# A change to a kernel

A Trainium2 kernel in Tile. Each change is traced through the code before it is run; then its result is given, and at the end why.

## The inputs

The reference program's inputs, by name, type and shape:

~~~text
x: float32 [8, 512, 512]
ctx_1024: float32 [8, 77, 512]
L0_xattn_Wq: float32 [512, 512]
L0_xattn_bq: float32 [512]
L0_xattn_Wk: float32 [512, 512]
L0_xattn_bk: float32 [512]
L0_xattn_Wv: float32 [512, 512]
L0_xattn_bv: float32 [512]
L0_xattn_Wo: float32 [512, 512]
L0_xattn_bo: float32 [512]
L0_ffn_ln1_weight: float32 [512]
L0_ffn_ln1_bias: float32 [512]
L0_ffn_ln2_weight: float32 [512]
L0_ffn_ln2_bias: float32 [512]
L0_ffn_qkv_weight: float32 [768, 512]
L0_ffn_proj_weight: float32 [512, 512]
L0_ffn_router_weight: float32 [512, 8]
L0_ffn_moe_w1: float32 [8, 512, 1024]
L0_ffn_moe_w2: float32 [8, 1024, 512]
~~~

## The kernel

This version passes the check below. Parts that the changes do not touch are left out, as marked.

~~~python
from contextlib import ExitStack
import concourse.bass as bass
import concourse.tile as tile
from concourse import mybir
from concourse._compat import with_exitstack
from concourse.masks import make_identity
F32 = mybir.dt.float32
FR = mybir.dt.float32r
I32 = mybir.dt.int32
AF = mybir.ActivationFunctionType
ALU = mybir.AluOpType
AX = mybir.AxisListType
PSUM = bass.MemoryType.PSUM
DRAM = bass.MemoryType.DRAM
P = 128
D = 512
C = D // P
S = 8
L = 512
NB = L // P
NT = S * NB
SK = 77
HPC = 4
HK = HPC * SK
KCH = 103
KOFF = (0, 103, 205)
G = 4
QKV = 768
QH = QKV // 2
LAGS = dict(ao=2, z=-1, cross=-5, z2=6, q=-1, sc=0, so=2, route=6, log=6, pl=7, s0=8, s1=8, at=1, n1=-5, n2=2, nz=-2, nz2=5, load=-6, soon=2, from_=25, per=2, tight=0, t0=30)
E = 8
F = 1024
FC = F // P
CAP = 1280
J = CAP // P
EPS = 1e-5
SCALE = 32.0 ** -0.5
NEG = -1.0e30
ZW = D + E
@with_exitstack
# ... lines 41 to 45 left out
):
    nc = tc.nc
    v, act, gp, pe = nc.vector, nc.scalar, nc.gpsimd, nc.tensor
    const = ctx.enter_context(tc.tile_pool(name="const", bufs=1))
    dram = ctx.enter_context(tc.tile_pool(name="dram", bufs=1, space=DRAM))
    zbuf = dram.tile([S * L, ZW], F32, name="zbuf")
    xbbuf = dram.tile([S * L, D], F32, name="xbbuf")
    obuf = dram.tile([S, P, C, 2, L], F32, name="obuf")
    vbuf = dram.tile([S, SK, 2, D], F32, name="vbuf")
    ident = const.tile([P, P], F32, name="ident")
    make_identity(nc, ident)
    ones_f = const.tile([P, P], F32, name="ones_f")
    gp.memset(ones_f, 1.0)
    ones = const.tile([P, P], FR, name="ones")
    v.tensor_copy(ones, ones_f)
    before_f = const.tile([P, P], F32, name="before_f")
# ... lines 62 to 65 left out
    before = const.tile([P, P], FR, name="before")
    v.tensor_copy(before, before_f)
    mhalf = const.tile([P, 2, NB], F32, name="mhalf")
    gp.memset(mhalf, -0.5)
    vecs = []
    def vec(ap, name):
        t = const.tile([P, C], F32, name=name)
        vecs.append((t, ap))
        return t
    bq_s, bk_s = vec(bq, "bq_s"), vec(bk, "bk_s")
    l1w, l1b = vec(ln1w, "l1w"), vec(ln1b, "l1b")
    l2w, l2b = vec(ln2w, "l2w"), vec(ln2b, "l2b")
    gidx = const.tile([P, E * J], I32, name="gidx")
    sidx = const.tile([P, E * J], I32, name="sidx")
    cnt = const.tile([P, E], I32, name="cnt")
    def passes(out, hi_l, lo_l, hi_r, lo_r, first, last, pin=False):
        ins = pe.matmul(out, hi_l, hi_r, start=first, stop=False)
        if pin:
            tc.keep_in_program_order(ins)
        pe.matmul(out, hi_l, lo_r, start=False, stop=False)
        pe.matmul(out, lo_l, hi_r, start=False, stop=last)
    def split(hi, lo, src, hi_eng, lo_eng):
        (hi_eng.copy if hi_eng is act else hi_eng.tensor_copy)(hi, src)
        lo_eng.tensor_tensor(lo, src, hi, ALU.subtract)
    def minus_mean_r(pool, mv, r):
        t = pool.tile(list(r.shape), F32, name="nmr")
        gp.tensor_tensor(t, mv[:, :, 0:1].rearrange("p t o -> p (t o)"), r, ALU.mult)
        gp.tensor_scalar(t, t, -1.0, None, ALU.mult)
        return t
    def load_weight(raws, hi, lo, w, n, tag="raw"):
        for c in range(C):
            raw = raws.tile([P, QKV], F32, name="raw", tag=tag)
            nc.sync.dma_start(out=raw[:, 0:n], in_=w[c * P : (c + 1) * P, :])
            split(hi[:, c, :], lo[:, c, :], raw[:, 0:n], act, v)
    with ExitStack() as st1:
        px = st1.enter_context(tc.tile_pool(name="a_x", bufs=2))
        pxt = st1.enter_context(tc.tile_pool(name="a_xt", bufs=2))
        pwq = st1.enter_context(tc.tile_pool(name="a_wq", bufs=1))
        pkt = st1.enter_context(tc.tile_pool(name="a_kt", bufs=1))
        pd0 = st1.enter_context(tc.tile_pool(name="a_d0", bufs=1))
        wts = st1.enter_context(tc.tile_pool(name="a_w", bufs=1))
        ps_t = st1.enter_context(tc.tile_pool(name="a_ps_t", bufs=2, space=PSUM))
        wq_h = pwq.tile([P, C, D], FR, name="wq_h")
        wq_l = pwq.tile([P, C, D], FR, name="wq_l")
        identr = wts.tile([P, P], FR, name="identr")
        v.tensor_copy(identr, ident)
        cmask_f = wts.tile([P, HPC, SK], F32, name="cmask_f")
        gp.memset(cmask_f, 0.0)
# ... lines 114 to 117 left out
        cmask = wts.tile([P, HK], FR, name="cmask")
        v.tensor_copy(cmask, cmask_f.rearrange("p j k -> p (j k)"))
        bo_s = pkt.tile([P, D], F32, name="bo_s")
        kT = pkt.tile([P, C, S * SK], F32, name="kT")
        kdiag = [
            p.tile([P, 2, C, HPC, SK], FR, name=f"kdiag{i}") for i, p in enumerate((pd0, wts))
        ]
        vdiag = [
            p.tile([KCH, 2, 3, C, P], FR, name=f"vdiag{i}") for i, p in enumerate((pd0, wts))
        ]
        for t in kdiag:
            gp.memset(t.bitcast(F32), 0.0)
        for t in vdiag:
            gp.memset(t.bitcast(F32), 0.0)
        xs, xTs, qs, pTs, scs = {}, {}, {}, {}, {}
        def load_x(s):
            x4 = px.tile([P, NB, D], F32, name="x4")
            nc.sync.dma_start(
                out=x4, in_=x[s * L : (s + 1) * L, :].rearrange("(t p) d -> p t d", p=P)
            )
            xs[s] = [x4]
        def stats_x(s, t):
            if t == 0:
                xs[s].append(px.tile([P, NB, 2], F32, name="mv"))
            st = px.tile([P, 6], F32, name="st")
            v.bn_stats(st, xs[s][0][:, t, :])
            v.bn_aggr(xs[s][1][:, t, :], st)
        def norm_x(s):
            mv = xs[s].pop()
            r = px.tile([P, NB], F32, name="r")
            gp.tensor_scalar(r, mv[:, :, 1:2].rearrange("p t o -> p (t o)"), EPS, None, ALU.add)
            gp.tensor_tensor(r, r, mhalf[:, 0, :], ALU.pow)
            xs[s] += [r, minus_mean_r(px, mv, r)]
            xTs[s] = pxt.tile([P, 2, C, L], FR, name="xT")
        def transpose_x(s, t):
            x4, r, nmr = xs[s]
            xn = px.tile([P, D], F32, name="xn")
            gp.tensor_scalar(
                xn, x4[:, t, :], r[:, t : t + 1], nmr[:, t : t + 1], ALU.mult, ALU.add
            )
            tps = ps_t.tile([P, C, P], F32, name="tp")
            for c in range(C):
                pe.transpose(tps[:, c, :], xn[:, c * P : (c + 1) * P], ident)
            ts = slice(t * P, (t + 1) * P)
            split(xTs[s][:, 0, :, ts], xTs[s][:, 1, :, ts], tps, act, v)
            gp.tensor_tensor(x4[:, t, :], x4[:, t, :], bo_s, ALU.add)
            if t == NB - 1:
                nc.sync.dma_start(
                    out=xbbuf[s * L : (s + 1) * L, :].rearrange("(t p) d -> p t d", p=P), in_=x4
                )
        with ExitStack() as st0:
            kp = st0.enter_context(tc.tile_pool(name="k_w", bufs=1))
            kr = st0.enter_context(tc.tile_pool(name="k_r", bufs=4))
            kv2 = st0.enter_context(tc.tile_pool(name="k_v", bufs=2))
            ps_k = st0.enter_context(tc.tile_pool(name="k_ps", bufs=2, space=PSUM))
            ps_v = st0.enter_context(tc.tile_pool(name="k_psv", bufs=2, space=PSUM))
            wk_h = kp.tile([P, C, D], FR, name="wk_h")
            wk_l = kp.tile([P, C, D], FR, name="wk_l")
            ct_h = kp.tile([P, C, S * SK], FR, name="ct_h")
            ct_l = kp.tile([P, C, S * SK], FR, name="ct_l")
            wv_h = kp.tile([P, C, D], FR, name="wv_h")
            wv_l = kp.tile([P, C, D], FR, name="wv_l")
            def take(hi, lo, src, n, c):
                raw = kr.tile([P, S * SK], F32, name="raw")
                nc.sync.dma_start(out=raw[:, 0:n], in_=src[c * P : (c + 1) * P, :])
                split(hi[:, c, :], lo[:, c, :], raw[:, 0:n], act, v)
            for c in range(C):
                take(ct_h, ct_l, ctxT, S * SK, c)
# ... lines 186 to 190 left out
            bv_s = kp.tile([P, D], F32, name="bv_s")
            nc.sync.dma_start(out=bv_s, in_=bv.partition_broadcast(P))
            nc.sync.dma_start(out=bo_s, in_=bo.partition_broadcast(P))
            load_x(0)
            for c in range(C):
                take(wq_h, wq_l, Wq, D, c)
            load_x(1)
            for m2 in range(C // 2):
                ms = (2 * m2, 2 * m2 + 1)
                kps = {m: ps_k.tile([P, 2, 512], F32, name="kps") for m in ms}
                for c in range(C):
                    for m in ms:
                        ws = slice(m * P, (m + 1) * P)
                        for h in range(2):
                            cols = slice(h * HK, (h + 1) * HK)
                            passes(
                                kps[m][:, h, 0:HK], wk_h[:, c, ws], wk_l[:, c, ws],
                                ct_h[:, c, cols], ct_l[:, c, cols], c == 0, c == C - 1,
                            )
# ... lines 210 to 214 left out
            for s in range(S):
                vps = ps_v.tile([SK, D], F32, name="vps")
                ks = slice(s * SK, (s + 1) * SK)
                for c in range(C):
                    passes(
# ... lines 220 to 222 left out
                raw = kr.tile([P, S * SK], F32, name="raw")
                vf = raw[:SK, 0:D]
                v.tensor_tensor(vf, vps, bv_s[:SK, :], ALU.add)
                vr = kv2.tile([SK, 2, D], FR, name="vr")
                split(vr[:, 0, :], vr[:, 1, :], vf, act, gp)
                nc.sync.dma_start(out=vbuf[s], in_=vr.bitcast(F32))
        p5, p4, p2, p3 = (
            st1.enter_context(tc.tile_pool(name=f"a_{n}", bufs=n, reuse_waits="tile"))
            for n in (5, 4, 2, 3)
        )
        ps_s = st1.enter_context(tc.tile_pool(name="a_ps_s", bufs=2, space=PSUM, reuse_waits="tile"))
        ps_m = st1.enter_context(tc.tile_pool(name="a_ps_m", bufs=2, space=PSUM, reuse_waits="tile"))
        def keys(s, j):
            kd = kdiag[s % 2]
            rows = slice(32 * j, 32 * j + 32)
            split(
                kd[rows, 0, :, j, :], kd[rows, 1, :, j, :],
                kT[rows, :, s * SK : (s + 1) * SK], act, gp,
            )
        def values(s):
            vd = vdiag[s % 2]
            for i in range(3):
                for j in range(HPC):
                    own = max(KOFF[i], i * KCH)
                    a, b = max(own, j * SK), min(KOFF[i] + KCH, (j + 1) * SK)
                    if a < b:
                        for hl in range(2):
                            nc.sync.dma_start(
                                out=vd[a - KOFF[i] : b - KOFF[i], hl, i, :, 32 * j : 32 * j + 32]
                                .bitcast(F32),
                                in_=vbuf[s, a - j * SK : b - j * SK, hl, :].rearrange(
                                    "k (c d) -> k c d", c=C
                                )[:, :, 32 * j : 32 * j + 32],
                            )
        def queries(s, m):
            qps = ps_m.tile([P, L], F32, name="mm")
            ws = slice(m * P, (m + 1) * P)
            for c in range(C):
                passes(
                    qps, wq_h[:, c, ws], wq_l[:, c, ws], xTs[s][:, 0, c, :], xTs[s][:, 1, c, :],
                    c == 0, c == C - 1,
                )
            q = p5.tile([P, 2, L], FR, name="q")
            act.activation(q[:, 0, :], qps, AF.Identity, bias=bq_s[:, m : m + 1])
            v.scalar_tensor_tensor(
                q[:, 1, :], qps, bq_s[:, m : m + 1], q[:, 0, :], ALU.add, ALU.subtract
            )
            qs[s, m] = q
        def scores(s, c, tp):
            q, kd = qs[s, c], kdiag[s % 2]
            kc = [kd[:, hl, c, :, :].rearrange("p j k -> p (j k)") for hl in range(2)]
            sps = ps_s.tile([P, 2, 512], F32, name="sps")
            for k in range(2):
                t = 2 * tp + k
                ts = slice(t * P, (t + 1) * P)
                if t == 0:
                    pe.matmul(sps[:, k, 0:HK], identr, cmask, start=True, stop=False)
                passes(sps[:, k, 0:HK], q[:, 0, ts], q[:, 1, ts], kc[0], kc[1], t > 0, True)
            sv = sps[:, :, 0:HK].rearrange("p k (j n) -> p k j n", n=SK)
            mx = p3.tile([P, 2, HPC], F32, name="mx")
            v.tensor_reduce(mx, sv, AX.X, ALU.max)
            gp.tensor_scalar(mx, mx, -SCALE, None, ALU.mult)
            sc = p4.tile([P, 2, HPC, SK], F32, name="sc")
            sm = p4.tile([P, 2, HPC], F32, name="sm")
            for k in range(2):
                for j in range(HPC):
                    act.activation(
                        sc[:, k, j, :], sps[:, k, j * SK : (j + 1) * SK], AF.Exp,
                        bias=mx[:, k, j : j + 1], scale=SCALE,
                        accum_out=sm[:, k, j : j + 1] if tp else None,
                    )
            scs[s, c, tp] = sc, sm
        def normalise_p(s, c, tp):
            sc, sm = scs[s, c, tp]
            if tp == 0:
                v.tensor_reduce(sm, sc, AX.X, ALU.add)
            v.reciprocal(sm, sm)
            gp.tensor_tensor(
                sc, sc, sm.unsqueeze(3).to_broadcast([P, 2, HPC, SK]), ALU.mult
            )
        def transpose_p(s, c, tp):
            if tp == 0:
                pTs[s, c] = p2.tile([KCH, 2, 3, L], FR, name="pT")
            pT, sc = pTs[s, c], scs.pop((s, c, tp))[0]
            for k in range(2):
                t = 2 * tp + k
                scf = sc[:, k, :, :].rearrange("p j n -> p (j n)")
                tps = ps_t.tile([P, C, P], F32, name="tp")
                for i in range(3):
                    pe.transpose(tps[:KCH, i, :], scf[:, KOFF[i] : KOFF[i] + KCH], ident)
                ts = slice(t * P, (t + 1) * P)
                split(pT[:, 0, :, ts], pT[:, 1, :, ts], tps[:KCH, 0:3, :], act, v)
        def attend(s, c):
            pT, vd = pTs.pop((s, c)), vdiag[s % 2]
            ops = ps_m.tile([P, L], F32, name="mm")
            for i in range(3):
                passes(
                    ops, vd[:, 0, i, c, :], vd[:, 1, i, c, :], pT[:, 0, i, :], pT[:, 1, i, :],
                    i == 0, i == 2,
                )
            o = p3.tile([P, 2, L], FR, name="o")
            split(o[:, 0, :], o[:, 1, :], ops, act, v)
            nc.sync.dma_start(out=obuf[s, :, c, :, :], in_=o.bitcast(F32))
        def unit(h):
            return h // 8, h // 2 % 4, h % 2
        H = S * C * 2
        for h in range(-14, H + 3):
            if 0 <= h < H:
                scores(*unit(h))
            if 0 <= h - 1 < H:
                normalise_p(*unit(h - 1))
            if 0 <= h - 2 < H:
                transpose_p(*unit(h - 2))
            if 0 <= h - 3 < H and h % 2 == 0:
                attend(*unit(h - 3)[:2])
            for s in range(S):
                d = h - 8 * s
                if d == -14 and s > 1:
                    load_x(s)
                if -12 <= d < -8:
                    stats_x(s, d + 12)
                if d == -9:
                    norm_x(s)
                if -8 <= d < -4:
                    transpose_x(s, d + 8)
                if -6 <= d < -2:
                    keys(s, d + 6)
                if d == -3:
                    values(s)
                if d in (-4, -2, 0, 2):
                    queries(s, d // 2 + 2)
    with ExitStack() as st2:
        def pool(name, bufs, **kw):
            return st2.enter_context(
                tc.tile_pool(name=name, bufs=bufs, reuse_waits="tile", **kw)
            )
# ... lines 359 to 371 left out
        phid = pool("b_hid", 9)
        ps_t = pool("b_ps_t", 2, space=PSUM)
        ps_m = pool("b_ps_m", 4, space=PSUM)
        ps_r = pool("b_ps_r", 1, space=PSUM)
        ps_i = pool("b_ps_i", 1, space=PSUM)
        wo_h = pwo.tile([P, C, D], FR, name="wo_h")
        wo_l = pwo.tile([P, C, D], FR, name="wo_l")
        load_weight(p4, wo_h, wo_l, Wo, D, "pr")
        def in_columns(b):
            t = pz.tile([P, D], F32, name="z").rearrange("p (c n) -> p c n", c=C)
            v.tensor_copy(t, b.unsqueeze(2).to_broadcast([P, C, P]))
            return t
        bc = in_columns(l1b)
        wqkv_h = pwqkv.tile([P, C, QKV], FR, name="wqkv_h")
        wqkv_l = pwqkv.tile([P, C, QKV], FR, name="wqkv_l")
        bps = [ps_m.tile([P, D], F32, name="mm") for _ in range(2)]
        for c in range(C):
            raw = p4.tile([P, QKV], F32, name="raw", tag="pr")
# ... lines 390 to 394 left out
            for h in range(2):
                pe.matmul(
                    bps[h][:, 0:QH], bc[:, c, :], raw[:, h * QH : (h + 1) * QH],
                    start=(c == 0), stop=(c == C - 1),
                )
        qb = pwqkv.tile([64, 2, QH], FR, name="qb")
        gp.memset(qb.bitcast(F32), 0.0)
        for h in range(2):
            hi = p4.tile([P, QH], FR, name="hi", tag="pr")
# ... lines 404 to 406 left out
        taken = wp.tile([P, E], FR, name="taken")
        gp.memset(taken.bitcast(F32), 0.0)
        idps = ps_i.tile([P, E * J], F32, name="idps")
        wpr_h = wp.tile([P, C, D], FR, name="wpr_h")
        wpr_l = wp.tile([P, C, D], FR, name="wpr_l")
        wrt = wp.tile([P, C, E], F32, name="wrt")
        rb = wp.tile([P, E], F32, name="rb")
        lsb = wp.tile([P, S, NB, E], F32, name="lsb")
        tok1 = wp.tile([P, S, NB], F32, name="tok1")
        first = wp.tile([P, NB, E], F32, name="first")
        ebase = wp.tile([P, NB, E], F32, name="ebase")
        col = wp.tile([P, P], F32, name="col")
        def prepare_later_steps():
            load_weight(p4, wpr_h, wpr_l, projT, D, "pr")
            nc.sync.dma_start(out=wrt, in_=router.rearrange("(c p) d -> p c d", p=P))
            bps = ps_r.tile([P, NB, E], F32, name="lps")
            bc = in_columns(l2b)
            for c in range(C):
                pe.matmul(
                    bps[:, 0, :], bc[:, c, :], wrt[:, c, :], start=(c == 0), stop=(c == C - 1)
                )
# ... lines 428 to 430 left out
            tok_i = wp.tile([P, S, NB], I32, name="tok_i")
            gp.iota(tok_i, pattern=[[L, S], [P, NB]], base=1, channel_multiplier=1)
            v.tensor_copy(tok1, tok_i)
            int8s = wp.tile([P, NB, E], I32, name="int8s")
# ... lines 435 to 437 left out
            col_i = wp.tile([P, P], I32, name="col_i")
            gp.iota(col_i, pattern=[[1, P]], base=0, channel_multiplier=0)
            v.tensor_copy(col, col_i)
        def transposed(src):
            tps = ps_t.tile([P, C, P], F32, name="tp")
            for c in range(C):
                ins = pe.transpose(tps[:, c, :], src[:, c * P : (c + 1) * P], ident)
                if c == 0:
                    tc.keep_in_program_order(ins)
            return tps
        HS = S // 2
        tiles = [(s, 0) for s in range(HS)]
# ... lines 450 to 453 left out
        kvs = {}
        ress, hids, zs, qs, scs, aos, z2s, mvs, rs = ({} for _ in range(9))
        def add_stats(key, k, ps, dst):
            if k % 2 == 0:
                mvs[key, k // 2] = psm.tile([P, 2, 2], F32, name=f"mv{key}")
            mv = mvs[key, k // 2][:, k % 2, :]
            v.scalar_tensor_tensor(dst, ps, 1.0, dst, ALU.mult, ALU.add, accum_out=mv[:, 0:1])
            v.tensor_scalar(mv[:, 0:1], mv[:, 0:1], -1.0 / D, None, ALU.mult)
            act.activation(ps, dst, AF.Square, bias=mv[:, 0:1], accum_out=mv[:, 1:2])
        def load(k):
            s, t = tiles[k]
            r0 = s * L + t * P
            res = pres.tile([P, D], F32, name="res")
            nc.sync.dma_start(out=res, in_=xbbuf[r0 : r0 + P, :])
            oT = pot.tile([P, C, 2, P], FR, name="oT")
            nc.sync.dma_start(out=oT.bitcast(F32), in_=obuf[s, :, :, :, t * P : (t + 1) * P])
            ress[k] = res, oT
        def cross_out(k):
            res, oT = ress[k]
            wps = ps_m.tile([P, D], F32, name="mm")
            for c in range(C):
                passes(
                    wps, oT[:, c, 0, :], oT[:, c, 1, :], wo_h[:, c, :], wo_l[:, c, :],
                    c == 0, c == C - 1, c == 0,
                )
            add_stats(1, k, wps, res)
        def norm1(u):
            mv = mvs.pop((1, u))
            var = mv[:, :, 1:2].rearrange("p t o -> p (t o)")
            r = psm.tile([P, 2, 2], F32, name="r")
            gp.tensor_scalar(r[:, 0, :], var, 1.0 / D, EPS, ALU.mult, ALU.add)
            gp.tensor_scalar(r[:, 1, :], var, (1.0 + EPS) / D, EPS * EPS, ALU.mult, ALU.add)
            gp.tensor_tensor(r, r, mhalf[:, :, 0:2], ALU.pow)
            nmr = psm.tile([P, 2, 2], F32, name="nmr1")
            mean = mv[:, :, 0:1].rearrange("p t o -> p o t")
            gp.tensor_tensor(nmr, r, mean.to_broadcast([P, 2, 2]), ALU.mult)
            rs[1, u] = r, nmr
        def norm_z(k):
            r, nmr = rs[1, k // 2]
            u = k % 2
            hid = phid.tile([P, D], F32, name="hid")
            z = pz.tile([P, D], F32, name="z")
            for i, dst in ((1, z), (0, hid)):
                act.activation(
                    dst, ress[k][0], AF.Identity, bias=nmr[:, i, u : u + 1],
                    scale=r[:, i, u : u + 1],
                )
            hids[k] = hid
            zs[k] = z
        def turn_z(k):
            hl = pz.tile([P, 2, C, P], FR, name="zThl")
            split(hl[:, 0], hl[:, 1], transposed(zs.pop(k)), act, v)
            zs[k] = hl
        def queries(k):
            s, t = tiles[k]
            hl = zs.pop(k)
            if s == 0:
                kvs[t] = pkv.tile([P, S, G, 64], F32, name="kv")
            q = pq.tile([P, G, 32, HPC], F32, name="q")
            for h in range(2):
                qps = ps_m.tile([P, D], F32, name="mm")
                cols = slice(h * QH, (h + 1) * QH)
                ins = pe.matmul(qps[:, 0:QH], ones[0:64, :], qb[:, h, :], start=True, stop=False)
                tc.keep_in_program_order(ins)
                for c in range(C):
                    passes(
                        qps[:, 0:QH], hl[:, 0, c, :], hl[:, 1, c, :],
                        wqkv_h[:, c, cols], wqkv_l[:, c, cols], False, c == C - 1,
                    )
                qv = qps[:, 0:QH].rearrange("p (g x) -> p g x", g=2)
                gs = slice(2 * h, 2 * h + 2)
                act.copy(
                    q[:, gs].rearrange("p g d j -> p g j d"),
                    qv[:, :, 0:128].rearrange("p g (j d) -> p g j d", d=32),
                )
                act.copy(kvs[t][:, s, gs, :], qv[:, :, 128:192])
            qs[k] = q
        def scores(k):
            s, t = tiles[k]
            n = s + 1
            q = qs.pop(k)
            sc = p3.tile([P, G, S, HPC], F32, name="sc")
            for g in range(G):
                pr = p4.tile([P, S, 32, HPC], F32, name="pr")
                gp.tensor_tensor(
                    pr[:, 0:n],
                    q[:, g].unsqueeze(1).to_broadcast([P, n, 32, HPC]),
                    kvs[t][:, 0:n, g, 0:32].unsqueeze(3).to_broadcast([P, n, 32, HPC]),
                    ALU.mult,
                )
                v.tensor_reduce(
                    sc[:, g, 0:n, :], pr[:, 0:n].rearrange("p n d j -> p n j d"), AX.X, ALU.add
                )
            scv = sc[:, :, 0:n, :]
            by_key = scv.rearrange("p g n j -> p g j n")
            mx = p2.tile([P, G, HPC], F32, name="mx")
            v.tensor_reduce(mx, by_key, AX.X, ALU.max)
            v.tensor_tensor(scv, scv, mx.unsqueeze(2).to_broadcast([P, G, n, HPC]), ALU.subtract)
            act.activation(scv, scv, AF.Exp, scale=SCALE)
            sm = p2.tile([P, G, HPC], F32, name="sm")
            v.tensor_reduce(sm, by_key, AX.X, ALU.add)
            v.reciprocal(sm, sm)
            v.tensor_tensor(scv, scv, sm.unsqueeze(2).to_broadcast([P, G, n, HPC]), ALU.mult)
            scs[k] = sc
        def attend(k):
            s, t = tiles[k]
            n = s + 1
            sc = scs.pop(k)
            ao = p2.tile([P, G, HPC, 32], F32, name="ao")
            for g in range(G):
                pr = p4.tile([P, S, HPC, 32], F32, name="pr")
                (v if g == 3 and n > 5 else gp).tensor_tensor(
                    pr[:, 0:n],
                    kvs[t][:, 0:n, g, 32:64].unsqueeze(2).to_broadcast([P, n, HPC, 32]),
                    sc[:, g, 0:n, :].unsqueeze(3).to_broadcast([P, n, HPC, 32]),
                    ALU.mult,
                )
                v.tensor_reduce(
                    ao[:, g], pr[:, 0:n].rearrange("p n j d -> p j d n"), AX.X, ALU.add
                )
            aos[k] = ao
        def turn_ao(k):
            ao = aos.pop(k)
            tps = ps_t.tile([P, C, P], F32, name="tp")
            for g in range(G):
                ins = pe.transpose(tps[:, g, :], ao[:, g].rearrange("p j d -> p (j d)"), ident)
                if g == 0:
                    tc.keep_in_program_order(ins)
            aT = p2.tile([P, 2, C, P], FR, name="aT")
            split(aT[:, 0], aT[:, 1], tps, act, v)
            aos[k] = aT
        def self_out(k):
            aT, hid, res = aos.pop(k), hids[k], ress.pop(k)[0]
            hps = ps_m.tile([P, D], F32, name="mm")
            for c in range(C):
# ... lines 589 to 597 left out
        def norm2(u):
            mv = mvs.pop((2, u))
            r = psm.tile([P, 2], F32, name="r2")
            gp.tensor_scalar(
                r, mv[:, :, 1:2].rearrange("p t o -> p (t o)"), 1.0 / D, EPS, ALU.mult, ALU.add
            )
            gp.tensor_tensor(r, r, mhalf[:, 0, 0:2], ALU.pow)
            nmr = psm.tile([P, 2], F32, name="nmr2")
            gp.tensor_tensor(nmr, r, mv[:, :, 0:1].rearrange("p t o -> p (t o)"), ALU.mult)
            rs[2, u] = r, nmr
        def norm_z2(k):
            s, t = tiles[k]
            r, nmr = rs[2, k // 2]
            u = k % 2
            z = p2.tile([P, D], F32, name="z2")
            act.activation(
                z, hids.pop(k), AF.Identity, bias=nmr[:, u : u + 1], scale=r[:, u : u + 1]
            )
            r0 = s * L + t * P
            nc.sync.dma_start(out=zbuf[r0 : r0 + P, 0:D], in_=z)
            z2s[k] = z
        def turn_z2(k):
            zT = p2.tile([P, C, P], F32, name="zT")
            act.copy(zT, transposed(z2s.pop(k)))
            z2s[k] = zT
        def logits(k):
            s, t = tiles[k]
            zT = z2s.pop(k)
            lps = ps_r.tile([P, E], F32, name="lps")
            for c in range(C):
                ins = pe.matmul(
                    lps, zT[:, c, :], wrt[:, c, :], start=(c == 0), stop=(c == C - 1)
                )
                if c == 0:
                    tc.keep_in_program_order(ins)
            v.tensor_tensor(lsb[:, s, t, :], lps, rb, ALU.add)
        routed = {}
        def small(name, *shape):
            return p2.tile([P, NB, *shape], F32, name=name)
        def over_e(a):
            return a.unsqueeze(2).to_broadcast([P, NB, E])
        def route(s):
            lps = lsb[:, s]
# ... lines 641 to 646 left out
            oh = p2.tile([P, 2, NB, E], F32, name="oh")
# ... lines 648 to 657 left out
            took = p2.tile([P, NB, E], FR, name="took")
            prev = p2.tile([P, NB, E], FR, name="prev")
# ... lines 660 to 665 left out
        def places(s):
            oh, m2, took, prev = routed[s]
            mm = ps_m.tile([P, D], F32, name="mm")
            rflat = mm[:, 0 : NB * E]
            rps = rflat.rearrange("p (t e) -> p t e", e=E)
            pe.matmul(rflat, before, took.rearrange("p t e -> p (t e)"), start=True, stop=False)
            pe.matmul(rflat, ones, prev.rearrange("p t e -> p (t e)"), start=False, stop=True)
            full, place = small("full", E), small("place", E)
            v.tensor_scalar(full, rps, float(CAP), float(4 * E * CAP), ALU.is_ge, ALU.mult)
            v.tensor_tensor(place, rps, ebase, ALU.add)
            v.tensor_tensor(place, place, full, ALU.add)
            tmp = p2.tile([P, 2, NB, E], F32, name="tmp")
            v.tensor_tensor(tmp, oh, place.unsqueeze(1).to_broadcast([P, 2, NB, E]), ALU.mult)
            pl = p2.tile([P, 2, NB], F32, name="pl")
            v.tensor_reduce(pl, tmp, AX.X, ALU.add)
            pl_i = p2.tile([P, 2, NB], I32, name="pl_i")
            v.tensor_copy(pl_i, pl)
            at_i = p2.tile([P, 2, 2, NB], I32, name="at_i")
            v.tensor_scalar(at_i[:, 0], pl_i, P - 1, None, ALU.bitwise_and)
            v.tensor_scalar(at_i[:, 1], pl_i, 7, None, ALU.logical_shift_right)
            at = p2.tile([P, 2, 2, NB], F32, name="at")
            v.tensor_copy(at, at_i)
            e2, pk = small("e2"), p2.tile([P, 2, NB], F32, name="pk")
            act.activation(e2, m2, AF.Exp)
# ... lines 690 to 693 left out
            weighted = p2.tile([P, 2, NB, E], F32, name="weighted")
# ... lines 695 to 701 left out
            )
            routed[s] = at
        def slots(s, k):
            at = routed[s]
            dif = p1.tile([P, NB, P], F32, name="dif")
            for t in range(NB):
                act.activation(
                    dif[:, t, :], col, AF.Abs, bias=at[:, 0, k, t : t + 1], scale=-1.0
                )
            to_row = p2.tile([P, NB, P], FR, name="to_row")
            act.activation(to_row, dif, AF.Relu, bias=ones_f[:, 0:1], scale=-1.0)
            to_tile = p2.tile([P, NB, E * J], FR, name="to_tile")
            sel = p1.tile([P, NB, E * J], F32, name="sel")
            v.tensor_tensor(
                sel, at[:, 1, k, :].unsqueeze(2).to_broadcast([P, NB, E * J]),
                col[:, 0 : E * J].unsqueeze(1).to_broadcast([P, NB, E * J]), ALU.is_equal,
            )
# ... lines 719 to 721 left out
            for t in range(NB):
                pe.matmul(
                    idps, to_row[:, t, :], to_tile[:, t, :],
                    start=(s == 0 and k == 0 and t == 0),
                    stop=(s == S - 1 and k == 1 and t == NB - 1),
                )
        for i in range(-6, NT + 11):
            def at_lag(f, lag):
                if 0 <= i + lag < NT:
                    f(i + lag)
            def at_pair(f, lag):
                if 0 <= i + lag < NT and (i + lag) % 2 == 1:
                    f((i + lag) // 2)
            g = LAGS
            def sooner(k):
                return max(0, min(g["soon"], (k - g["from_"]) // g["per"]))
            def at_z2(f, lag):
                for k in range(NT):
                    if k + lag - sooner(k) == i:
                        f(k)
            def at_batch(f, lag):
                for k in range(NT):
                    if tiles[k][1] == NB - 1 and k + lag - sooner(k) - (g["tight"] if k>=g["t0"] else 0) == i:
                        f(tiles[k][0])
            at_lag(load, -g["load"])
# ... lines 747 to 751 left out
            at_z2(turn_z2, g["z2"])
            at_lag(queries, -g["q"])
            at_lag(scores, -g["sc"])
            at_lag(self_out, -g["so"])
            at_z2(logits, g["log"])
            at_batch(route, g["route"])
            at_batch(places, g["pl"])
            at_batch(lambda s: slots(s, 0), g["s0"])
            at_batch(lambda s: slots(s, 1), g["s1"])
            at_lag(attend, -g["at"])
            at_pair(norm1, -g["n1"])
            at_pair(norm2, -g["n2"])
            at_lag(norm_z, -g["nz"])
            at_z2(norm_z2, g["nz2"])
        cps = ps_r.tile([P, E], F32, name="lps")
        pe.matmul(cps, ones, taken, start=True, stop=True)
        v.tensor_copy(cnt, cps)
        ids = p1.tile([P, E * J], F32, name="ids")
        none = p1.tile([P, E * J], F32, name="none")
# ... lines 771 to 776 left out
    with ExitStack() as st3:
        def pool(name, bufs, **kw):
            return st3.enter_context(
                tc.tile_pool(name=name, bufs=bufs, reuse_waits="tile", **kw)
            )
# ... lines 782 to 786 left out
        p4 = pool("c_4", 4)
        ps_t = pool("c_ps_t", 2, space=PSUM)
        ps_h = pool("c_ps_h", 2, space=PSUM)
        ps_y = pool("c_ps_y", 4, space=PSUM)
        NP = 2 * P
# ... lines 792 to 798 left out
        zg = [p1.tile([P, 2, ZW], F32, name=f"zg{i}") for i in range(3)]
        xe = [px.tile([P, 2, C, NP], FR, name=f"xe{i}") for i in range(3)]
        def place_of(e, g):
            return 2 if g % 2 else (e + g // 2) % 2 if g == 0 else e % 2
        def gather(e, g):
            for i in range(2):
                c0 = e * J + 2 * g + i
                gp.indirect_dma_start(
                    out=zg[place_of(e, g)][:, i, :], out_offset=None, in_=zbuf[:, :],
                    in_offset=bass.IndirectOffsetOnAxis(ap=gidx[:, c0 : c0 + 1], axis=0),
                )
        def prepare(e, g):
            src, dst = zg[place_of(e, g)], xe[place_of(e, g)]
            f = p1.tile([P, C, NP], F32, name="xf")
            for c2 in range(2):
                tps = ps_t.tile([P, 2, NP], F32, name="tp")
                for k in range(2):
                    c = 2 * c2 + k
                    for i in range(2):
                        ins = pe.transpose(
                            tps[:, k, i * P : (i + 1) * P], src[:, i, c * P : (c + 1) * P], ident
                        )
                        if c + i == 0:
                            tc.keep_in_program_order(ins)
                    act.activation(
                        f[:, c, :], tps[:, k, :], AF.Identity,
                        bias=l2b[:, c : c + 1], scale=l2w[:, c : c + 1],
                    )
                cs = slice(2 * c2, 2 * c2 + 2)
                split(dst[:, 0, cs, :], dst[:, 1, cs, :], f[:, cs, :], v, gp)
        def load_weights(e):
            wpool = wsets[e % 2]
            w1h = wpool[0].tile([P, FC, C, P], FR, name="w1h")
            w1l = wpool[1].tile([P, FC, C, P], FR, name="w1l")
            w2h = wpool[2].tile([P, FC, D], FR, name="w2h")
            w2l = wpool[3].tile([P, FC, D], FR, name="w2l")
            w1v = w1[e].rearrange("(c p) f -> p c f", p=P)
            def kept(ins):
                if e > 0:
                    tc.keep_in_program_order(ins)
            def steps():
                for f in range(FC):
                    raw = raws.tile([P, C, P], F32, name="raw")
# ... lines 842 to 845 left out
                for f in range(FC):
                    raw = raws.tile([P, D], F32, name="raw")
                    nc.sync.dma_start(out=raw, in_=w2[e, f * P : (f + 1) * P, :])
                    kept(act.copy(w2h[:, f], raw))
                    (v if e > 0 else gp).tensor_tensor(w2l[:, f], raw, w2h[:, f], ALU.subtract)
                    yield
            return (w1h, w1l, w2h, w2l), steps()
        def pair(e, g, ws, ahead, steps=()):
            steps = iter(steps)
            w1h, w1l, w2h, w2l = ws
            z, xs = zg[place_of(e, g)], xe[place_of(e, g)]
            rg = p2.tile([P, 2, D], F32, name="rg")
            for i in range(2):
# ... lines 859 to 864 left out
            for f2 in range(FC // 2):
                hps = ps_h.tile([P, 2, NP], F32, name="hps")
                for k in range(2):
                    f = 2 * f2 + k
                    for c in range(C):
                        passes(
                            hps[:, k, :], w1h[:, f, c, :], w1l[:, f, c, :],
                            xs[:, 0, c, :], xs[:, 1, c, :], c == 0, c == C - 1,
                        )
                hf = p2.tile([P, 2, NP], F32, name="hf")
                tc.keep_in_program_order(act.activation(hf, hps, AF.Gelu_apprx_tanh))
                h = p4.tile([P, 2, 2, NP], FR, name="h")
                split(h[:, 0], h[:, 1], hf, v, v)
                hs.append(h)
                next(steps, None)
            for eg in ahead:
                prepare(*eg)
            for _ in range(FC // 2):
                next(steps, None)
            ys = [ps_y.tile([P, D], F32, name="yps") for _ in range(2)]
            for i in range(2):
                cs = slice(i * P, (i + 1) * P)
                for f in range(FC):
                    h, k = hs[f // 2], f % 2
# ... lines 889 to 904 left out
        def single(e, g, ws):
            w1h, w1l, w2h, w2l = ws
            z, xs = zg[place_of(e, g)], xe[place_of(e, g)]
            c0 = e * J + 2 * g
            rg = p2.tile([P, 2, D], F32, name="rg")
# ... lines 910 to 913 left out
            hps = [ps_y.tile([P, D], F32, name="yps") for _ in range(2)]
            hfs = [p2.tile([P, C, P], F32, name="hf") for _ in range(2)]
            hs = [p4.tile([P, 2, C, P], FR, name="h") for _ in range(2)]
            ys = ps_y.tile([P, D], F32, name="yps")
            def fc1(k, cs):
                for c in cs:
                    fs = slice(C * k, C * k + C)
                    passes(
                        hps[k], xs[:, 0, c, 0:P], xs[:, 1, c, 0:P],
                        w1h[:, fs, c, :], w1l[:, fs, c, :], c == 0, c == C - 1, True,
                    )
            def turn(k):
                tps = ps_t.tile([P, C, P], F32, name="tp")
                for c in range(C):
                    ins = pe.transpose(tps[:, c, :], hfs[k][:, c, :], ident)
                    if c == 0:
                        tc.keep_in_program_order(ins)
                split(hs[k][:, 0], hs[k][:, 1], tps, act, v)
            def fc2(k, cs):
                for c in cs:
                    f = C * k + c
                    passes(
                        ys, hs[k][:, 0, c, :], hs[k][:, 1, c, :], w2h[:, f, :], w2l[:, f, :],
                        f == 0, f == FC - 1, True,
                    )
# ... lines 939 to 956 left out
            )
        ws, steps = load_weights(0)
        for _ in steps:
            pass
        gather(0, 0)
        prepare(0, 0)
        for e in range(E):
            gather(e, 1)
            nxt, steps = load_weights(e + 1) if e + 1 < E else (None, ())
            pair(e, 0, ws, [(e, 1)], steps)
            gather(e, 2)
            if e + 1 < E:
# ... lines 969 to 980 left out
def kernel(**inputs):
# ... lines 982 to 985 left out
    def chunks(t):
        return t.reshape(C, P).T
    X, N = "L0_xattn_", "L0_ffn_"
# ... lines 989 to 1002 left out
    arrays, args = {}, []
    for name, t in given:
        t = _np.ascontiguousarray(t)
        arrays[f"in_{name}_dram"] = t
        args.append(
            nc.dram_tensor(f"in_{name}_dram", t.shape, F32, kind="ExternalInput").ap()
        )
    args.append(nc.dram_tensor("out_dram", (S * L, D), F32, kind="ExternalOutput").ap())
# ... lines 1011 to 1015 left out
~~~

## The check

Each version is built for the chip and then run in the instruction-level simulator with its race detector on. The run must end, and the outputs must be finite and agree with the reference within bounds. A version can fail by a data race, a semaphore race, a deadlock, NaN or inf, wrong values, a read of memory that it has not written, or a refusal by the build. The simulator fills memory that was never written with NaN and refuses most reads of bytes that still belong to an earlier tile. Tile gives a tile its slot at its first write; tiles of one tag take their slots in the order in which the code first writes them, while other ready work may be reordered; a deadlock over slots is found when the kernel is built. The race detector takes semaphore waits and drains, with what follows from them, as order. Queue order serves between TensorE's matmuls and transposes, except in the row-tile case below; on another engine it does not order a compute instruction's write after an earlier compute instruction's read, whatever the distance. It also counts as data races, when nothing orders them, two engines on one PSUM bank and 32-partition quadrant, reads included; two matmuls from different row tiles of one tiling mode into one bank and quadrant; and two Pool instructions in which different Q7 cores both read or both write the same 16 partitions, the cores being counted from each operand's start partition. A wait on an engine's compute instruction covers its earlier compute instructions. Most reads of SBUF or PSUM bytes last written under another tensor's name are refused, padding included.

## Change 1, to the kernel above

~~~diff
--- before.py
+++ after.py
@@ -34,6 +34,12 @@
 CAP = 1280
 J = CAP // P
 EPS = 1e-5
+T_MX, T_EXP, T_SUM, T_NP = 0.25, 0.55, 1.0, 1.3
+T_TR, T_SP = (1.65, 1.72), (1.75, 1.9)
+T_AT, T_O = 2.1, 0.5
+T_Q, T_Q2, T_SQ = -1.75, -1.2, -0.95
+T_LOAD, T_STAT, T_NORM, T_VAL = -19.5, -16.5, -12.6, -4.5
+T_XN, T_XT, T_XR, T_KEY = -11.9, -10.15, -9.9, -6.4
 SCALE = 32.0 ** -0.5
 NEG = -1.0e30
 ZW = D + E
@@ -129,7 +135,7 @@
             gp.memset(t.bitcast(F32), 0.0)
         for t in vdiag:
             gp.memset(t.bitcast(F32), 0.0)
-        xs, xTs, qs, pTs, scs = {}, {}, {}, {}, {}
+        xs, xns, xTs, qs, pTs, scs, tpss, oss = ({} for _ in range(8))
         def load_x(s):
             x4 = px.tile([P, NB, D], F32, name="x4")
             nc.sync.dma_start(
@@ -149,17 +155,22 @@
             gp.tensor_tensor(r, r, mhalf[:, 0, :], ALU.pow)
             xs[s] += [r, minus_mean_r(px, mv, r)]
             xTs[s] = pxt.tile([P, 2, C, L], FR, name="xT")
-        def transpose_x(s, t):
+        def scale_x(s, t):
             x4, r, nmr = xs[s]
             xn = px.tile([P, D], F32, name="xn")
             gp.tensor_scalar(
                 xn, x4[:, t, :], r[:, t : t + 1], nmr[:, t : t + 1], ALU.mult, ALU.add
             )
+            xns[s, t] = xn
+        def turn_x(s, t):
+            xn = xns.pop((s, t))
             tps = ps_t.tile([P, C, P], F32, name="tp")
             for c in range(C):
                 pe.transpose(tps[:, c, :], xn[:, c * P : (c + 1) * P], ident)
             ts = slice(t * P, (t + 1) * P)
             split(xTs[s][:, 0, :, ts], xTs[s][:, 1, :, ts], tps, act, v)
+        def store_x(s, t):
+            x4 = xs[s][0]
             gp.tensor_tensor(x4[:, t, :], x4[:, t, :], bo_s, ALU.add)
             if t == NB - 1:
                 nc.sync.dma_start(
@@ -254,14 +265,17 @@
                                     "k (c d) -> k c d", c=C
                                 )[:, :, 32 * j : 32 * j + 32],
                             )
-        def queries(s, m):
-            qps = ps_m.tile([P, L], F32, name="mm")
+        def queries(s, m, half):
+            if half == 0:
+                qs[s, m] = ps_m.tile([P, L], F32, name="mm")
             ws = slice(m * P, (m + 1) * P)
-            for c in range(C):
+            for c in (2 * half, 2 * half + 1):
                 passes(
-                    qps, wq_h[:, c, ws], wq_l[:, c, ws], xTs[s][:, 0, c, :], xTs[s][:, 1, c, :],
-                    c == 0, c == C - 1,
-                )
+                    qs[s, m], wq_h[:, c, ws], wq_l[:, c, ws],
+                    xTs[s][:, 0, c, :], xTs[s][:, 1, c, :], c == 0, c == C - 1,
+                )
+        def split_q(s, m):
+            qps = qs[s, m]
             q = p5.tile([P, 2, L], FR, name="q")
             act.activation(q[:, 0, :], qps, AF.Identity, bias=bq_s[:, m : m + 1])
             v.scalar_tensor_tensor(
@@ -278,10 +292,16 @@
                 if t == 0:
                     pe.matmul(sps[:, k, 0:HK], identr, cmask, start=True, stop=False)
                 passes(sps[:, k, 0:HK], q[:, 0, ts], q[:, 1, ts], kc[0], kc[1], t > 0, True)
+            scs[s, c, tp] = sps
+        def largest(s, c, tp):
+            sps = scs[s, c, tp]
             sv = sps[:, :, 0:HK].rearrange("p k (j n) -> p k j n", n=SK)
             mx = p3.tile([P, 2, HPC], F32, name="mx")
             v.tensor_reduce(mx, sv, AX.X, ALU.max)
             gp.tensor_scalar(mx, mx, -SCALE, None, ALU.mult)
+            scs[s, c, tp] = sps, mx
+        def exps(s, c, tp):
+            sps, mx = scs[s, c, tp]
             sc = p4.tile([P, 2, HPC, SK], F32, name="sc")
             sm = p4.tile([P, 2, HPC], F32, name="sm")
             for k in range(2):
@@ -292,26 +312,30 @@
                         accum_out=sm[:, k, j : j + 1] if tp else None,
                     )
             scs[s, c, tp] = sc, sm
-        def normalise_p(s, c, tp):
+        def sums(s, c, tp):
             sc, sm = scs[s, c, tp]
             if tp == 0:
                 v.tensor_reduce(sm, sc, AX.X, ALU.add)
             v.reciprocal(sm, sm)
+        def normalise_p(s, c, tp):
+            sc, sm = scs[s, c, tp]
             gp.tensor_tensor(
                 sc, sc, sm.unsqueeze(3).to_broadcast([P, 2, HPC, SK]), ALU.mult
             )
-        def transpose_p(s, c, tp):
-            if tp == 0:
+        def transpose_p(s, c, tp, k):
+            sc = scs[s, c, tp][0]
+            scf = sc[:, k, :, :].rearrange("p j n -> p (j n)")
+            tps = ps_t.tile([P, C, P], F32, name="tp")
+            for i in range(3):
+                pe.transpose(tps[:KCH, i, :], scf[:, KOFF[i] : KOFF[i] + KCH], ident)
+            tpss[s, c, tp, k] = tps
+        def split_p(s, c, tp, k):
+            if tp == 0 and k == 0:
                 pTs[s, c] = p2.tile([KCH, 2, 3, L], FR, name="pT")
-            pT, sc = pTs[s, c], scs.pop((s, c, tp))[0]
-            for k in range(2):
-                t = 2 * tp + k
-                scf = sc[:, k, :, :].rearrange("p j n -> p (j n)")
-                tps = ps_t.tile([P, C, P], F32, name="tp")
-                for i in range(3):
-                    pe.transpose(tps[:KCH, i, :], scf[:, KOFF[i] : KOFF[i] + KCH], ident)
-                ts = slice(t * P, (t + 1) * P)
-                split(pT[:, 0, :, ts], pT[:, 1, :, ts], tps[:KCH, 0:3, :], act, v)
+            pT, tps = pTs[s, c], tpss.pop((s, c, tp, k))
+            t = 2 * tp + k
+            ts = slice(t * P, (t + 1) * P)
+            split(pT[:, 0, :, ts], pT[:, 1, :, ts], tps[:KCH, 0:3, :], act, v)
         def attend(s, c):
             pT, vd = pTs.pop((s, c)), vdiag[s % 2]
             ops = ps_m.tile([P, L], F32, name="mm")
@@ -320,37 +344,49 @@
                     ops, vd[:, 0, i, c, :], vd[:, 1, i, c, :], pT[:, 0, i, :], pT[:, 1, i, :],
                     i == 0, i == 2,
                 )
+            oss[s, c] = ops
+        def store_o(s, c):
+            ops = oss.pop((s, c))
             o = p3.tile([P, 2, L], FR, name="o")
             split(o[:, 0, :], o[:, 1, :], ops, act, v)
             nc.sync.dma_start(out=obuf[s, :, c, :, :], in_=o.bitcast(F32))
-        def unit(h):
-            return h // 8, h // 2 % 4, h % 2
         H = S * C * 2
-        for h in range(-14, H + 3):
-            if 0 <= h < H:
-                scores(*unit(h))
-            if 0 <= h - 1 < H:
-                normalise_p(*unit(h - 1))
-            if 0 <= h - 2 < H:
-                transpose_p(*unit(h - 2))
-            if 0 <= h - 3 < H and h % 2 == 0:
-                attend(*unit(h - 3)[:2])
-            for s in range(S):
-                d = h - 8 * s
-                if d == -14 and s > 1:
-                    load_x(s)
-                if -12 <= d < -8:
-                    stats_x(s, d + 12)
-                if d == -9:
-                    norm_x(s)
-                if -8 <= d < -4:
-                    transpose_x(s, d + 8)
-                if -6 <= d < -2:
-                    keys(s, d + 6)
-                if d == -3:
-                    values(s)
-                if d in (-4, -2, 0, 2):
-                    queries(s, d // 2 + 2)
+        steps = []
+        def at(time, f, *args):
+            steps.append((time, len(steps), f, args))
+        for h in range(H):
+            s, c, tp = u = h // 8, h // 2 % 4, h % 2
+            at(h, scores, *u)
+            at(h + T_MX, largest, *u)
+            at(h + T_EXP, exps, *u)
+            at(h + T_SUM, sums, *u)
+            at(h + T_NP, normalise_p, *u)
+            for k in range(2):
+                at(h + T_TR[k], transpose_p, *u, k)
+                at(h + T_SP[k], split_p, *u, k)
+            if tp == 1:
+                at(h + T_AT, attend, s, c)
+                at(h + T_AT + T_O, store_o, s, c)
+            else:
+                at(h + T_Q, queries, s, c, 0)
+                at(h + T_Q2, queries, s, c, 1)
+                at(h + T_SQ, split_q, s, c)
+        for s in range(S):
+            b = 8 * s
+            if s > 1:
+                at(b + T_LOAD, load_x, s)
+            for t in range(NB):
+                at(b + T_STAT + t, stats_x, s, t)
+                at(b + T_XN + 2 * t, scale_x, s, t)
+                at(b + T_XT + 2 * t, turn_x, s, t)
+                at(b + T_XR + 2 * t, store_x, s, t)
+                at(b + T_KEY + t, keys, s, t)
+            at(b + T_NORM, norm_x, s)
+            at(b + T_VAL, values, s)
+        steps.sort(key=lambda x: x[:2])
+        with tc.manual_schedule():
+            for time, _, f, args in steps:
+                f(*args)
     with ExitStack() as st2:
         def pool(name, bufs, **kw):
             return st2.enter_context(
~~~

### Trace

1. Hunks in order.
   - Constants: the `T_*` times at module level. No memory.
   - Dicts: eight names from `({} for _ in range(8))`, adding `xns`, `tpss` and `oss`.
   - `transpose_x` becomes `scale_x`, `turn_x` and `store_x`. Tags `xn` (2 slots) and `tp` (2 banks), tile `x4`, and `xbbuf`.
   - `queries` is cut into two halves plus `split_q`. Tag `mm` (2 banks) and `q` (5 slots).
   - `scores` becomes `scores`, `largest` and `exps`. Tag `sps` (2 slots of 2 banks), `mx`, `sc`, `sm`.
   - `normalise_p` gives up its sum and reciprocal to `sums`.
   - `transpose_p` and `split_p` now run per `k`. Tags `tp` and `pT` (2 slots).
   - `attend` gives up its evacuation to `store_o`. Tags `mm` and `o`.
   - The loop becomes a sorted list of timed calls under `tc.manual_schedule()`.

2. Python names. Eight names stand left of the eight dicts. `s, c, tp = u = h // 8, h // 2 % 4, h % 2` unpacks and also keeps the tuple, so `*u` gives three arguments and `*u, k` gives four, matching `transpose_p(s, c, tp, k)`. `lambda x: x[:2]` has its own `x`, so the input `x` used by `load_x` is not rebound. The index `len(steps)` is unique, so functions are never compared. The later `at` in `places` and `slots` is a local there. This closes.

3. Does every producer come before its consumer in the sorted order? Times for unit h:
   - `scores` h, `largest` h+0.25, `exps` h+0.55, `sums` h+1.0, `normalise_p` h+1.3.
   - Transposes h+1.65 and h+1.72, splits h+1.75 and h+1.9.
   - For odd h, `attend` h+2.1 and `store_o` h+2.6.
   
   The value in `scs` goes `sps`, then `(sps, mx)`, then `(sc, sm)`, and each reader unpacks the form current at its time. `sums(h)` ties with `scores(h+1)`; they touch different keys and the lower index goes first. For `tp == 0` the `sm` bytes come from `v.tensor_reduce`, for `tp == 1` from `accum_out`, both before `v.reciprocal`. No unwritten read here.

4. Queries. For even h, half 0 at h-1.75, half 1 at h-1.2, `split_q` at h-0.95, first `scores` at h. Half 0 runs c=0,1 and half 1 runs c=2,3, so `start` falls on c=0 only and `stop` on c=3 only. `split_q` reads the PSUM tile out of `qs[s, m]`, and the unchanged `qs[s, m] = q` replaces it afterwards.
   
   Could a matmul between the halves clear the group's bits? For s=0, m=1 (h=2) the halves are at 0.25 and 0.8. The Trainium skill's PSUM page says a first matmul clears bits over its own 2 KiB bank and written quadrants. Any other tile is in another bank, and no second `mm` tile is written in that span. The partial sum survives.

5. Tag `mm`, two slots. Modulo 2, a query tile lives from 0.25 to 1.05, and an attend tile (odd h) from 1.1 to 1.6. At h=8: query 6.25 to 7.05. Attend of unit 5: 7.1 to 7.6. Next query: 8.25. At most one is live, so a writer never depends on a release placed after it.

6. Tag `tp` is the tighter one. In a period: k=0 written at .65, k=1 at .72, k=0 read out at .75, `turn_x` at .85, k=1 read out at .9. `turn_x` falls there because -10.15+2t+8s has fraction .85. At .72 both slots are full; at .85 the k=0 tile has been read for the last time by `split_p`, so one slot can be had. `turn_x` evacuates its own tile within the call. Had `turn_x` come between .72 and .75, three tiles would be needed; the constants keep it out. For the last x tile (s=7, t=3, 51.85) the pattern is the same. Slots suffice.

7. `sps`: written at h, last read at h+0.55, next written at h+1. The four banks of `ps_s`, two of `ps_t` and two of `ps_m` make 8, unchanged. In `split`, VectorE's read of PSUM also reads `hi`, which ScalarE writes from the same tile, so the two PSUM reads are ordered by data. In `split_q` the second instruction reads `q[:, 0, :]`, with the same effect. `largest` and `exps` are joined through `mx`. No bank is read by two engines unordered.

8. `x4`, two slots, the longest-lived. `load_x(s)` is at 8s-19.5. The last access of `x4` for s-2 is the store DMA in `store_x(s-2, 3)` at 8(s-2)-9.9+6 = 8s-19.9. First case: `load_x(2)` at -3.5 against -3.9. Last: `load_x(7)` at 36.5 against 36.1. The release comes earlier in the order by 0.4. The load waits on that DMA and everything it needs is earlier. No cycle.

9. Does `store_x` overwrite rows still wanted? `stats_x` ends at 8s-13.5, `norm_x` is at 8s-12.6, `scale_x(t)` at 8s-11.9+2t and `store_x(t)` at 8s-9.9+2t. Both of the latter are Pool instructions, and the write after the read needs a wait; it is a tracked tile access, as in the old body. In `norm_x`, `xs[s].pop()` takes `mv`, leaving `[x4, r, nmr]`; `xs[s][0]` is still `x4`.

10. `xn`: made at 8s-11.9+2t, read at 8s-10.15+2t, next made at 8s-9.9+2t, so one is live. `r` and `nmr` for s-2 end at 8s-21.9, before the new ones at 8s-12.6. `mv` for s-2 ends long before 8s-16.5.

11. `xT`: first written by `turn_x(s, 0)` at 8s-10.15. The last read of s-2 is `queries(s-2, 3, 1)` at 8(s-2)+6-1.2 = 8s-11.2, earlier. The last write, t=3, is at 8s-4.15, before the first query at 8s-1.75.

12. `pT`: taken at h+1.75 for even h, last read at (h+1)+2.1 = h+3.1, next pair's at h+3.75. Its last column block lands at (h+1)+1.9 = h+2.9, before `attend` at h+3.1. All four `ts` slices are written: t = 2*tp+k gives 0 to 3. `sc` (4 slots) lives h+0.55 to h+1.72, `q` (5 slots) about two units, `mx` and `o` (3 slots) briefly.

13. Block diagonals. `keys(s, j)` runs 8s-6.4 to 8s-3.4. The last `scores` of s-2 is at 8s-9, the first of s at 8s. `values(s)` at 8s-4.5; the last `attend` of s-2 is at 8(s-2)+7+2.1 = 8s-6.9, the first of s at 8s+3.1. A move of either write across those reads would have given wrong values; neither crosses. `vbuf` is written before the list begins.

14. Engine legality. Pool still touches only SBUF, `xn`, `x4`, `mx`, `sc` and key parts among it. Shapes and dtypes are unchanged. If `tc.manual_schedule()` keeps the written order, steps 3 to 13 show each dependency and slot release pointing backwards, so no engine or DMA queue can close a cycle.

15. Weighing. No fault was found. The riskiest new access is the `turn_x` write to a `tp` bank between the two `split_p` calls, closed by `T_SP` reading out k=0 at .75 before .85. Next is `load_x(s)`, 0.4 behind the store of s-2. The remaining doubt is the new schedule mode. The forecast is that the version meets the check.

Verdict before the run: it passes the check (chance of passing: 87 in 100).

### Result

The version passed the check.

## Why change 1 passed

A near version deadlocked:

~~~text
DeadlockException: Deadlock detected!
Tile x4_606 (needed by I-607, InstDMACopy from kernel.py::141) is waiting for a slot of tag 'x4' (without tag= or offset=, a tile's tag is its name) of pool 'a_x' (bufs=2); all of that tag's slots are held by x4_208, x4_226.
If the tiles on a line above must be live at the same time, raise bufs= for their tag or give some of them another tag.
  line 1047, in kernel: with tile.TileContext(nc, schedule_with_timeline_sim=True) as tc:
~~~

From that version to this one:

~~~diff
--- before.py
+++ after.py
@@ -39,5 +39,5 @@
 T_AT, T_O = 2.1, 0.5
 T_Q, T_Q2, T_SQ = -1.75, -1.2, -0.95
-T_LOAD, T_STAT, T_NORM, T_VAL = -20, -16.5, -12.6, -4.5
+T_LOAD, T_STAT, T_NORM, T_VAL = -19.5, -16.5, -12.6, -4.5
 T_XN, T_XT, T_XR, T_KEY = -11.9, -10.15, -9.9, -6.4
 SCALE = 32.0 ** -0.5
~~~

The place where the near version broke is the `x4` tag: pool `a_x` has `bufs=2`, and tiles 0 and 1 are loaded before the timed list starts. `load_x(2)` therefore needs the slot of tile 0, whose last access is the `xbbuf` DMA in `store_x(0, 3)`, reached at `T_XR + 2 * t` = -9.9 + 6 = -3.9.

With `T_LOAD` at -19.5 the load falls at 16 - 19.5 = -3.5, after that store. With -20 it falls at -4, which is 0.1 ahead of it. The near version's message fits: `x4_606`, needed by an `InstDMACopy`, waits while `x4_208` and `x4_226` hold both slots. These are likely tiles 2, 0 and 1. The order written under `tc.manual_schedule()` left the release behind the load that needed it.

For every later s the margin is the same: the load is at 8s - 19.5 and the store of s-2 at 8s - 19.9. The slot rule comes from the message and the check's text; the times come from the code. The other tags close likewise: in `tp`, `split_p` for k=0 at .75 ends the use of one bank before `turn_x` at .85, and `mm` has one live tile at a time.

The trace in hindsight. The forecast was right. Step 8 decided it: it counted two slots, put `load_x(2)` at -3.5 against the store at -3.9, and found the 0.4 margin that the near version lacks. Step 15 ranked the `tp` bank as riskiest and `load_x` next; both were closed with correct times. Step 14 rested on a guess about `tc.manual_schedule()`, that it keeps the written order. The pass and the near version's deadlock both fit that guess. The pass also settles the doubt over slot cycles on the other tags, since such a deadlock is found when the kernel is built; no run on the chip is shown.

To carry over. When a loop is recast as timed calls under a manual schedule, compare for each tag the time of every new first write with the last accesses of the tag's earlier tiles, to see that one of its `bufs` slots can be had, including tiles taken before the timed list starts and store DMAs that end a tile's use.
